# A change to a kernel

A Trainium2 kernel in raw Bass. Each change is traced through the code before it is run; then its result is given, and at the end why.

## The inputs

From the reference program:

~~~python
kernel_name = 'mk_flamingo_gated_d1_seqx_r4_9ecc74'
~~~

The reference program's inputs, by name, type and shape:

~~~text
x: float32 [16, 128, 512]
ctx_2048: float32 [16, 128, 512]
g_xattn: float32 [1]
g_ffn: float32 [1]
L0_xattn_Wq: float32 [128, 128]
L0_xattn_bq: float32 [128]
L0_xattn_Wk: float32 [128, 128]
L0_xattn_bk: float32 [128]
L0_xattn_Wv: float32 [128, 128]
L0_xattn_bv: float32 [128]
L0_xattn_Wo: float32 [128, 128]
L0_xattn_bo: float32 [128]
L0_ffn_gate_up_packed: int32 [2816, 64]
L0_ffn_gate_up_scales: float16 [4, 2816]
L0_ffn_down_packed: int32 [512, 176]
L0_ffn_down_scales: float16 [11, 512]
~~~

## The kernel

This version passes the check below. Parts that the changes do not touch are left out, as marked.

~~~python
from contextlib import ExitStack
import numpy as np
import concourse.bass as bass
from concourse import mybir
ALU = mybir.AluOpType
ACT = mybir.ActivationFunctionType
AXIS_X = mybir.AxisListType.X
F32 = mybir.dt.float32
F32R = mybir.dt.float32r
BF16 = mybir.dt.bfloat16
F16 = mybir.dt.float16
FP8E3 = mybir.dt.float8e3
U32 = mybir.dt.uint32
P = 128
B = 16
T = 512
HEADS = 8
KC = P // HEADS
ROT = KC // 2
KT = T // P
INNER = 1408
IT = INNER // P
GU = 2 * INNER // P
LN_EPS = 1e-5
RMS_EPS = 1e-6
SCORE_SCALE = KC ** -0.5
STACK = 64
PARTS = 3
# ... lines 29 to 34 stand in the diff
        ps = lambda name, shape, dt: ctx.enter_context(nc.psum_tensor(name, shape, dt))
        sem = lambda name: ctx.enter_context(nc.semaphore(name))
        gu_words, dn_words = GU * T // 8, KT * INNER // 8
        words = gu_words + dn_words
        packed = sb("packed", [P, words], U32)
        part_a = sb("part_a", [P, words], U32)
        part_b = sb("part_b", [P, words], U32)
        sign = sb("sign", [P, words], U32)
        gu_vals = sb("gu_vals", [P, GU, 2, T // 2], BF16)
        dn_vals = sb("dn_vals", [P, KT, 2, INNER // 2], BF16)
        gu_sc16 = sb("gu_sc16", [KT * GU, P], F16)
        dn_sc16 = sb("dn_sc16", [IT * KT, P], F16)
        gu_sc32 = sb("gu_sc32", [KT * GU, P], F32)
# ... lines 48 to 55 stand in the diff
        ident_in = sem("ident_in")
        bits = sem("bits")
# ... lines 58 to 160 stand in the diff
        sb = lambda name, shape, dt: ctx.enter_context(nc.sbuf_tensor(name, shape, dt))
# ... lines 162 to 172 stand in the diff
        stats = [sb(f"stats{p}", [P, 6], F32) for p in two]
# ... lines 174 to 185 stand in the diff
        stored = [sem(f"stored{p}") for p in two]
        consts = sem("consts")
        stat = sem("stat")
        dev = sem("dev")
# ... lines 190 to 192 left out
        biased = sem("biased")
        swapped = sem("swapped")
        cosine = sem("cosine")
        rotated = sem("rotated")
        heads = sem("heads1")
# ... lines 198 to 224 stand in the diff
                        sp.wait_ge(projected, b + 1)
                        load(b + 2, p)
                        sp.wait_ge(rests, 2 * b + 2)
                        sp.wait_ge(v_ready, b + 1)
                        store(b, p)
                for p in two:
                    b = B - 2 + p
                    sp.wait_ge(rests, 2 * b + 2)
                    sp.wait_ge(v_ready, b + 1)
                    store(b, p)
                for p in two:
                    sp.wait_ge(stored[p], STORES * (B // 2))
            def vector_step(dve, i, p, first):
# ... lines 238 to 241 left out
                dve.sem_inc(passed, 1)
                nc.vector.bn_aggr(moments[p][:], stats[p][:]).then_inc(stat, 1)
                dve.wait_ge(dev, b + 1)
                nc.vector.reciprocal(rstd[p][:, 1:2], rstd[p][:, 0:1]).then_inc(inv, 1)
                dve.wait_ge(inv, b + 1)
                nc.vector.tensor_scalar(xn[p][:], xt[p][:], moments[p][:, 0:1], rstd[p][:, 1:2], ALU.subtract,
# ... lines 248 to 261 stand in the diff
                nc.vector.tensor_tensor(vt[p][:, :, :, 0:KC],
# ... lines 263 to 281 stand in the diff
                vector_rotate(dve, 0, 1, True)
                vector_step(dve, 1, 1, False)
                with dve.Fori(1, B // 2 - 1) as i:
                    for p in two:
                        vector_rotate(dve, i, p, False)
                        vector_step(dve, i + 1, p, False)
                for p in two:
                    vector_rotate(dve, B // 2 - 1, p, False)
            def scalar_dev(act, i, p):
# ... lines 291 to 337 stand in the diff
                    for p in two:
                        pool_step(pool, i, p, False)
            def tensor_step(pe, i, p, first):
                b = i * 2 + p
# ... lines 342 to 358 stand in the diff
                    for p in two:
                        tensor_step(pe, i, p, False)
UNITS = 4
TILES = HEADS * KT
PER_SLOT = TILES // (UNITS * QUAD)
HALF_LOADS = 8
def score_tiles(unit, slot):
    ahead, n = (2, 0) if unit == UNITS - 1 else (1, unit + 1)
    first = (n * QUAD + slot) * PER_SLOT
    return ahead, list(range(first, first + PER_SLOT))
def attend(nc, d, keep):
    with ExitStack() as ctx:
        sb = lambda name, shape, dt: ctx.enter_context(nc.sbuf_tensor(name, shape, dt))
        ps = lambda name, shape, dt: ctx.enter_context(nc.psum_tensor(name, shape, dt))
        sem = lambda name: ctx.enter_context(nc.semaphore(name))
        two = range(2)
# ... lines 375 to 392 left out
        const_in = sem("const2_in")
# ... lines 394 to 407 left out
        passed = sem("passed2")
# ... lines 409 to 417 left out
        with nc.Block() as block:
# ... lines 419 to 447 left out
            def _(sp):
                sp.wait_ge(blank, 6)
                for q in two:
                    for j in range(QUAD):
                        rows = slice((q * QUAD + j) * KC, (q * QUAD + j + 1) * KC)
                        sp.dma_start(wo[q][2 * KC * j:2 * KC * j + KC, :], d["woT"][rows, :]).then_inc(const_in, 16)
                sp.dma_start(bias_o[:], d["bo"].rearrange("(p a) -> p a", a=1)).then_inc(const_in, 16)
                sp.dma_start(gate_in[:, 0:1], d["g_xattn"].rearrange("(a n) -> a n", a=1).to_broadcast([P, 1])).then_inc(const_in, 16)
                sp.dma_start(gate_in[:, 1:2], d["g_ffn"].rearrange("(a n) -> a n", a=1).to_broadcast([P, 1])).then_inc(const_in, 16)
                for b in two:
                    load_half(sp, b, b, 0)
                    load_half(sp, b, b, 1)
                    load_v(sp, b, b)
                load_max(sp, 0, 0)
                sync_step(sp, 0, 0, True, True)
                sync_step(sp, 1, 1, False, True)
                with sp.Fori(1, B // 2 - 1) as i:
                    for p in two:
                        sync_step(sp, i * 2 + p, p, False, True)
                sync_step(sp, B - 2, 0, False, False)
            def score(pe, b, p, tiles):
                rows = slice(0, MAX_ROW)
                for n in tiles:
                    head, qt = n // KT, n % KT
                    at = b * TILES + n
                    if n == 0:
                        pe.wait_ge(half_in[p][0], (b // 2 if isinstance(b, int) else (b - p) // 2) * 16 * HALF_LOADS + 16 * HALF_LOADS)
                    if n == TILES // 2:
                        pe.wait_ge(half_in[p][1], (b // 2 if isinstance(b, int) else (b - p) // 2) * 16 * HALF_LOADS + 16 * HALF_LOADS)
                    if not (isinstance(b, int) and at < 2):
                        pe.wait_ge(maxed, at - 1)
                    nc.tensor.matmul(s_ps[n % 2][:], q_stack[p][rows, head, qt * P:(qt + 1) * P],
                                     k_stack[p][rows, head // 2, :], start=True, stop=True).then_inc(scored, 1)
            def turn_max(pe, b, p, first):
# ... lines 482 to 484 left out
                nc.tensor.transpose(misc_ps[0:HEADS * KT, 0:P], row_max[p][:].rearrange("p h k -> p (h k)"),
                                    keep["ident"][:]).then_inc(max_turned, 1)
            def values(pe, b, p, half, part):
                quad = half // 2
                at = b * UNITS + half
                kt, cols = 2 * (half % 2) + part // 2, slice(T // 2 * (part % 2), T // 2 * (part % 2 + 1))
                if part == 0:
                    pe.wait_ge(expd, at * QUAD + QUAD)
                    if half == 0:
                        pe.wait_ge(v_in[p], (b // 2 if isinstance(b, int) else (b - p) // 2) * 16 + 16)
                    if half % 2 == 0 and not (isinstance(b, int) and b == 0 and quad == 0):
                        pe.wait_ge(pv_out, b * 2 + quad)
                for j in range(QUAD):
                    rows = slice(2 * KC * j, 2 * KC * (j + 1))
                    last = nc.tensor.matmul(pv_ps[rows, cols], v_ones[p][:, kt, quad * QUAD + j, :],
                                            probs[half % 2][:, j, part // 2, cols], start=(kt == 0 and part % 2 == 0),
                                            stop=(kt == KT - 1 and part % 2 == 1))
                if part == 3:
                    last.then_inc(pv_done, 1)
            def mix(pe, b, p):
                pe.wait_ge(quad_done, b * 2 + 2)
                pe.wait_ge(max_neg, B if isinstance(b, int) and b == B - 1 else b + 2)
                for q in two:
                    last = nc.tensor.matmul(misc_ps[:], wo[q][:], heads_out[q][:], start=(q == 0), stop=(q == 1))
                last.then_inc(mixed, 1)
            def tensor_step(pe, b, p, first, left):
                for unit in range(UNITS):
                    for slot in range(QUAD):
                        at = b * 16 + unit * QUAD + slot
# ... lines 514 to 517 left out
                        if unit == 0 and slot == 0:
                            pe.wait_ge(max_in[p], (b // 2 if isinstance(b, int) else (b - p) // 2) * 16 + 16)
                        if not (first and unit == 0 and slot < 2):
                            pe.wait_ge(expd, at - 1)
                        head = (unit // 2) * QUAD + slot
                        for k in range(2):
                            kt = 2 * (unit % 2) + k
                            mm = nc.tensor.matmul(st_ps[slot % 2][:, k, :], k_stack[p][:, head // 2, kt * P:(kt + 1) * P],
                                                  q_stack[p][:, head, :], start=True, stop=True)
                        mm.then_inc(st_done, 1)
                        if unit == UNITS - 1 and slot == 0 and left:
                            turn_max(pe, b + 1, 1 - p, first)
                        score(pe, b + ahead, (p + ahead) % 2, tiles[1:])
                        if unit:
# ... lines 532 to 538 stand in the diff
                pe.wait_ge(const_in, 16 * 11)
                score(pe, 0, 0, range(TILES))
                turn_max(pe, 0, 0, True)
                score(pe, 1, 1, range(TILES // UNITS))
                tensor_step(pe, 0, 0, True, 2)
                tensor_step(pe, 1, 1, False, 2)
                with pe.Fori(1, B // 2 - 1) as i:
                    for p in two:
                        tensor_step(pe, i * 2 + p, p, False, 2)
                tensor_step(pe, B - 2, 0, False, 1)
                tensor_step(pe, B - 1, 1, False, 0)
                for part in range(QUAD):
                    values(pe, B - 1, 1, UNITS - 1, part)
                mix(pe, B - 1, 1)
            def quad_out(act, b, quad):
# ... lines 554 to 556 left out
                nc.scalar.activation(sums_of[:], pv_ps[:], ACT.Copy).then_inc(pv_out, 1)
            def quad_inverse(act, b, quad):
# ... lines 559 to 561 left out
                nc.scalar.activation(scale_of[:], scale_of[:], ACT.Exp, scale=-1.0).then_inc(inverses, 1)
            def gate(act, b):
                act.wait_ge(mixed, b + 1)
                if not (isinstance(b, int) and b == 0):
                    act.wait_ge(x_ok, b)
                nc.scalar.activation(attn[:], misc_ps[:], ACT.Identity, bias=gate_bias[:], scale=keep["gates"][:, 0:1]).then_inc(attn_ok, 1)
            def scalar_step(act, b, p, first):
                for unit in range(UNITS):
                    done = (b - 1, 1) if unit == 1 else (b, 0)
                    for slot in range(QUAD):
                        if slot == 0 and unit % 2 and not (first and unit == 1):
                            quad_out(act, *done)
                        at = b * 16 + unit * QUAD + slot
                        act.wait_ge(st_done, at + 1)
                        if slot == 0 and not (first and unit < 2):
                            act.wait_ge(pv_done, b * UNITS + unit - 1)
# ... lines 578 to 584 stand in the diff
                act.wait_ge(const_in, 16 * 11)
                nc.scalar.activation(keep["gates"][:], gate_in[:], ACT.Tanh).then_inc(gated, 1)
                nc.scalar.preload_act_table_set("natural_log_exp_and_others")
                act.wait_ge(blank, 7)
                scalar_step(act, 0, 0, True)
                scalar_step(act, 1, 1, False)
                with act.Fori(1, B // 2) as i:
                    for p in two:
                        scalar_step(act, i * 2 + p, p, False)
                quad_out(act, B - 1, 1)
                quad_inverse(act, B - 1, 1)
                gate(act, B - 1)
            def maxima(dve, b, p, tiles):
                for n in tiles:
                    head, qt = n // KT, n % KT
# ... lines 600 to 604 left out
            def negate(dve, b, p):
                dve.wait_ge(max_turned, b + 1)
                if not (isinstance(b, int) and b < 2):
                    dve.wait_ge(max_in[p], (b // 2 if isinstance(b, int) else (b - p) // 2) * 16)
                nc.vector.tensor_scalar(neg_max[p][:], misc_ps[0:HEADS * KT, 0:P], -1.0, None, ALU.mult).then_inc(max_neg, 1)
            def quad_sums(dve, b, quad):
                dve.wait_ge(pv_out, b * 2 + quad + 1)
                dve.sem_inc(passed, 1)
                nc.vector.stream_shuffle(scale_of[:], sums_of[:], spread).then_inc(sums_up, 1)
            def quad_scale(dve, b, quad):
# ... lines 615 to 617 left out
                nc.vector.tensor_tensor(heads_out[quad][:], sums_of[:], scale_of[:], ALU.mult).then_inc(quad_done, 1)
# ... lines 619 to 633 left out
            def _(dve):
# ... lines 635 to 640 left out
                dve.wait_ge(const_in, 16 * 11)
# ... lines 642 to 667 left out
            def _(pool):
                for p in two:
                    load_x(pool, p, p)
                with pool.Fori(0, B // 2 - 1) as i:
                    for p in two:
                        residual(pool, i * 2 + p, p, i, True)
                for p in two:
                    residual(pool, B - 2 + p, p, B // 2 - 1, False)
def feed_forward(nc, d, keep):
    with ExitStack() as ctx:
        sb = lambda name, shape, dt: ctx.enter_context(nc.sbuf_tensor(name, shape, dt))
        ps = lambda name, shape, dt: ctx.enter_context(nc.psum_tensor(name, shape, dt))
        sem = lambda name: ctx.enter_context(nc.semaphore(name))
        two = range(2)
        groups = B // GROUP
        xg = [sb(f"xg{p}", [P, GROUP, T], F32) for p in two]
        xn = sb("xn_ffn", [P, GROUP, T], F32)
# ... lines 685 to 702 left out
        consts = sem("consts3")
# ... lines 704 to 707 left out
        turned = sem("turned3")
        heads = sem("heads3")
        rests = sem("rests3")
# ... lines 711 to 716 left out
        down = sem("down")
        squared = sem("squared")
        rooted = sem("rooted")
        scaled = sem("scaled3")
        y_ok = sem("y_ok")
        stored = [sem(f"stored3{p}") for p in two]
        with nc.Block() as block:
            @block.sync
            def _(sp):
                def load(g, p):
                    sp.dma_start(xg[p][:], keep["x_dram"][bass.ds(g * GROUP, GROUP)].rearrange("j p t -> p j t")).then_inc(xg_in[p], 16)
                def store(g, p):
                    sp.wait_ge(y_ok, g * GROUP + GROUP)
                    sp.dma_start(d["out"][bass.ds(g * GROUP, GROUP)].rearrange("j p t -> p j t"), y_out[p][:]).then_inc(stored[p], 16)
                for p in two:
                    load(p, p)
                with sp.Fori(0, groups // 2 - 1) as i:
                    for p in two:
                        g = i * 2 + p
                        store(g, p)
                        load(g + 2, p)
                for p in two:
                    store(groups - 2 + p, p)
                for p in two:
                    sp.wait_ge(stored[p], 16 * (groups // 2))
# ... lines 742 to 782 left out
            def _(dve):
                nc.vector.memset(eps[:, 0:1], LN_EPS).then_inc(consts, 1)
                nc.vector.memset(eps[:, 1:2], RMS_EPS).then_inc(consts, 1)
                normalise(dve, 0, 0, 0)
                vector_group(dve, 0, 0, False)
                vector_group(dve, 0, 1, False)
                if groups > 4:
                    with dve.Fori(1, groups // 2 - 1) as i:
                        for p in two:
                            vector_group(dve, i, p, False)
                vector_group(dve, groups // 2 - 1, 0, False)
                vector_group(dve, groups // 2 - 1, 1, True)
# ... lines 795 to 819 left out
            def _(act):
                act.wait_ge(consts, 2)
                deviations(act, 0)
                scalar_group(act, 0, False)
                with act.Fori(1, groups - 1) as g:
                    scalar_group(act, g, False)
                scalar_group(act, groups - 1, True)
            def gate_up(pe, g, t):
# ... lines 828 to 833 left out
                for half, col in ((0, t * P), (1, INNER + t * P)):
                    for k in range(KT):
                        head = keep["gu_head"][:, k, col:col + P]
                        nc.tensor.matmul(gu_ps[t % 2][:, half], head, x_head[:, k], start=(k == 0), stop=False)
                        nc.tensor.matmul(gu_ps[t % 2][:, half], head, x_rest[:, k], start=False, stop=False)
                    for k in range(KT):
                        last = nc.tensor.matmul(gu_ps[t % 2][:, half], keep["gu_rest"][:, k, col:col + P], x_bf16[:, k],
                                                start=False, stop=(k == KT - 1))
                last.then_inc(gu_done, 1)
            def project_down(pe, g, t, first):
                at = g * IT + t
                pe.wait_ge(h_heads, at + 1)
                pe.wait_ge(h_rests, at + 1)
                pe.wait_ge(h_bf16s, at + 1)
                if t == 0 and not first:
                    pe.wait_ge(y_ok, g * GROUP)
                for j in range(GROUP):
                    cols = slice(j * P, (j + 1) * P)
                    for n, (h, w) in enumerate(((h_head, "dn_head"), (h_rest, "dn_head"), (h_bf16, "dn_rest"))):
                        last = nc.tensor.matmul(y_ps[:, j, :], h[t % 2][:, cols], keep[w][:, t, :],
                                                start=(t == 0 and n == 0), stop=(t == IT - 1 and n == 2))
                last.then_inc(down, 1)
            def tensor_group(pe, g, first):
                pe.wait_ge(normed, g * GROUP + GROUP)
                if not first:
                    pe.wait_ge(hid_ok, g * IT)
                for k in range(KT):
                    for j in range(GROUP):
                        last = nc.tensor.transpose(gu_ps[k // 2][:, k % 2, j * P:(j + 1) * P], xn[:, j, k * P:(k + 1) * P],
                                                   keep["ident"][:])
                    last.then_inc(turned, 1)
# ... lines 865 to 870 left out
            def _(pe):
                tensor_group(pe, 0, True)
                with pe.Fori(1, groups) as g:
                    tensor_group(pe, g, False)
def build(nc, d):
    with ExitStack() as ctx:
        sb = lambda name, shape, dt: ctx.enter_context(nc.sbuf_tensor(name, shape, dt))
        keep = {
            "ident": sb("ident", [P, P], F32),
            "gates": sb("gates", [P, 2], F32),
            "gu_head": sb("gu_head", [P, KT, 2 * INNER], F32R),
            "gu_rest": sb("gu_rest", [P, KT, 2 * INNER], BF16),
            "dn_head": sb("dn_head", [P, IT, T], F32R),
            "dn_rest": sb("dn_rest", [P, IT, T], BF16),
            "qk_dram": nc.dram_tensor("qk_scratch", [B, 2, HEADS, 2, KC, T], F32).ap(),
            "v_dram": nc.dram_tensor("v_scratch", [B, P, KT * HEADS * 2 * KC], F32).ap(),
            "x_dram": nc.dram_tensor("x_scratch", [B, P, T], F32).ap(),
        }
        unpack_weights(nc, d, keep)
        project(nc, d, keep)
        attend(nc, d, keep)
        feed_forward(nc, d, keep)
def kernel(**inputs):
    import concourse.bacc as bacc
    from concourse.bass_utils import run_bass_kernel_spmd
    a = {k: np.ascontiguousarray(v) for k, v in inputs.items()}
# ... lines 897 to 912 stand in the diff
    d = {name: nc.dram_tensor(name + "_dram", v.shape, mybir.dt.from_np(v.dtype), kind="ExternalInput").ap()
         for name, v in arrays.items()}
    d["out"] = nc.dram_tensor("out_dram", (B, P, T), F32, kind="ExternalOutput").ap()
# ... lines 916 to 918 left out
~~~

## The check

Each version is built for the chip and then run in the instruction-level simulator with its race detector on. The run must end, and the outputs must be finite and agree with the reference within bounds. A version can fail by a data race, a semaphore race, a deadlock, NaN or inf, wrong values, a read of memory that it has not written, or a refusal by the build. The simulator fills memory that was never written with NaN and refuses most reads of bytes that still belong to an earlier tile.

## Change 1, to the kernel above

~~~diff
--- before.py
+++ after.py
@@ -29,6 +29,8 @@
 MAX_ROW = P - 1
 QUAD = 4
 GROUP = 4
+AHEAD = 4
+TILES_W = GU + KT * -(-IT // KT)
 def unpack_weights(nc, d, keep):
     with ExitStack() as ctx:
         sb = lambda name, shape, dt: ctx.enter_context(nc.sbuf_tensor(name, shape, dt))
@@ -48,8 +50,8 @@
         dn_sc32 = sb("dn_sc32", [IT * KT, P], F32)
         gu_sc = sb("gu_sc", [P, KT, GU], F32)
         dn_sc = sb("dn_sc", [P, IT, KT], F32)
-        wtile = [sb(f"wtile{p}", [P, T], F32) for p in range(2)]
-        wt_ps = [ps(f"wt_ps{p}", [P, KT, P], F32) for p in range(2)]
+        wtile = [sb(f"wtile{p}", [P, T], F32) for p in range(AHEAD)]
+        wt_ps = [ps(f"wt_ps{p}", [P, KT, P], F32) for p in range(AHEAD)]
         sc_ps = ps("sc_ps", [P, KT * GU + IT * KT], F32)
         packed_in = sem("packed_in")
         scales_in = sem("scales_in")
@@ -58,103 +60,139 @@
         scales_f32 = sem("scales_f32")
         scales_t = sem("scales_t")
         scales_ok = sem("scales_ok")
-        vals_ok = sem("vals_ok")
-        scaled = sem("scaled")
+        gu_ok = sem("gu_ok")
+        dn_ok = sem("dn_ok")
+        scaled = [sem("scaled_even"), sem("scaled_odd")]
         turned = sem("turned")
         heads = sem("heads")
         rests = sem("rests")
         chunks = [(t, g0, min(KT, IT - g0)) for t in range(KT) for g0 in range(0, IT, KT)]
+        half = gu_words // 2
+        pieces = (slice(0, half), slice(half, gu_words), slice(gu_words, words))
+        LOOPED = GU // AHEAD
+        def source(t):
+            if isinstance(t, int) and t >= GU:
+                row, g0, groups = chunks[t - GU]
+                return groups, [dn_vals[:, row, o, g0 * 64:(g0 + groups) * 64] for o in range(2)], dn_sc[:, g0:g0 + groups, row]
+            return (KT, [gu_vals[:, bass.ds(t, 1), o, :].rearrange("p a c -> p (a c)") for o in range(2)],
+                    gu_sc[:, :, bass.ds(t, 1)].rearrange("p g a -> p (g a)"))
+        def place(kind, t):
+            if isinstance(t, int) and t >= GU:
+                row, g0, groups = chunks[t - GU]
+                return keep["dn_" + kind][:, g0:g0 + groups, row * P:(row + 1) * P]
+            return keep["gu_" + kind][:, :, bass.ds(t * P, P)]
+        def scale_tile(tensor_tensor, t, p):
+            groups, vals, scales = source(t)
+            for odd in range(2):
+                out = wtile[p][:, 0:groups * P].rearrange("p (g c two) -> p g c two", g=groups, two=2)[:, :, :, odd]
+                last = tensor_tensor(out, vals[odd].rearrange("p (g c) -> p g c", g=groups),
+                                     scales.unsqueeze(2).to_broadcast([P, groups, P // 2]), ALU.mult)
+            last.then_inc(scaled[p % 2], 1)
         with nc.Block() as block:
             @block.sync
             def _(sp):
-                sp.dma_start(packed[:, 0:gu_words].rearrange("p (t w) -> p t w", t=GU),
-                             d["gate_up_packed"].rearrange("(t p) w -> p t w", p=P)).then_inc(packed_in, 16)
-                sp.dma_start(packed[:, gu_words:words].rearrange("p (t w) -> p t w", t=KT),
-                             d["down_packed"].rearrange("(t p) w -> p t w", p=P)).then_inc(packed_in, 16)
+                for n in range(2):
+                    rows = slice(n * INNER, (n + 1) * INNER)
+                    sp.dma_start(packed[:, pieces[n]].rearrange("p (t w) -> p t w", t=IT),
+                                 d["gate_up_packed"][rows, :].rearrange("(t p) w -> p t w", p=P)).then_inc(packed_in, 16)
                 sp.dma_start(gu_sc16[:], d["gate_up_scales"].rearrange("g (t o) -> (g t) o", o=P)).then_inc(scales_in, 16)
                 sp.dma_start(dn_sc16[:], d["down_scales"].rearrange("g (t o) -> (g t) o", o=P)).then_inc(scales_in, 16)
+                sp.dma_start(packed[:, pieces[2]].rearrange("p (t w) -> p t w", t=KT),
+                             d["down_packed"].rearrange("(t p) w -> p t w", p=P)).then_inc(packed_in, 16)
                 sp.dma_start(keep["ident"][:], d["ident"]).then_inc(ident_in, 16)
             @block.vector
             def _(dve):
-                dve.wait_ge(packed_in, 32)
-                nc.vector.tensor_scalar(part_a[:], packed[:], 0x07070707, 3, ALU.bitwise_and,
-                                        ALU.logical_shift_left).then_inc(bits, 1)
-                nc.vector.tensor_scalar(sign[:], packed[:], 0x08080808, 4, ALU.bitwise_and,
-                                        ALU.logical_shift_left).then_inc(bits, 1)
-                nc.vector.tensor_scalar(part_b[:], packed[:], 0x70707070, 1, ALU.bitwise_and,
-                                        ALU.logical_shift_right).then_inc(bits, 1)
-                dve.wait_ge(bits, 3)
-                nc.vector.tensor_tensor(part_a[:], part_a[:], sign[:], ALU.bitwise_or).then_inc(bits, 1)
-                nc.vector.tensor_scalar(packed[:], packed[:], 0x80808080, None, ALU.bitwise_and).then_inc(bits, 1)
-                dve.wait_ge(bits, 5)
-                nc.vector.tensor_tensor(part_b[:], part_b[:], packed[:], ALU.bitwise_or).then_inc(bits, 1)
+                for n, w in enumerate(pieces):
+                    dve.wait_ge(packed_in, 16 * n + 16 if n == 0 else 48)
+                    nc.vector.tensor_scalar(part_a[:, w], packed[:, w], 0x07070707, 3, ALU.bitwise_and,
+                                            ALU.logical_shift_left).then_inc(bits, 1)
+                    nc.vector.tensor_scalar(sign[:, w], packed[:, w], 0x08080808, 4, ALU.bitwise_and,
+                                            ALU.logical_shift_left).then_inc(bits, 1)
+                    nc.vector.tensor_scalar(part_b[:, w], packed[:, w], 0x70707070, 1, ALU.bitwise_and,
+                                            ALU.logical_shift_right).then_inc(bits, 1)
+                    dve.wait_ge(bits, 6 * n + 3)
+                    nc.vector.tensor_tensor(part_a[:, w], part_a[:, w], sign[:, w], ALU.bitwise_or).then_inc(bits, 1)
+                    nc.vector.tensor_scalar(packed[:, w], packed[:, w], 0x80808080, None, ALU.bitwise_and).then_inc(bits, 1)
+                    dve.wait_ge(bits, 6 * n + 5)
+                    nc.vector.tensor_tensor(part_b[:, w], part_b[:, w], packed[:, w], ALU.bitwise_or).then_inc(bits, 1)
+                dve.wait_ge(scales_t, 2)
+                nc.vector.tensor_copy(gu_sc[:].rearrange("p g t -> p (g t)"), sc_ps[:, 0:KT * GU]).then_inc(scales_ok, 1)
+                nc.vector.tensor_copy(dn_sc[:].rearrange("p g t -> p (g t)"), sc_ps[:, KT * GU:]).then_inc(scales_ok, 1)
+                dve.wait_ge(bits, 18)
+                for odd, part in ((0, part_a), (1, part_b)):
+                    by = part[:, pieces[2]].bitcast(FP8E3)
+                    nc.vector.tensor_copy(dn_vals[:, :, odd, :], by.rearrange("p (t c) -> p t c", t=KT)).then_inc(dn_ok, 1)
+                def step(t, p):
+                    dve.wait_ge(heads, t + 1)
+                    nc.vector.tensor_tensor(place("rest", t), wt_ps[p][:, 0:source(t)[0], :], place("head", t).bitcast(F32),
+                                            ALU.subtract).then_inc(rests, 1)
+                    if p % 2 == 0 and not (isinstance(t, int) and t + 2 >= TILES_W):
+                        scale_tile(nc.vector.tensor_tensor, t + 2, (p + 2) % AHEAD)
                 dve.wait_ge(scales_ok, 2)
-                def scale_tile(buf, vals, scales, groups):
-                    for odd in range(2):
-                        out = buf[:, 0:groups * P].rearrange("p (g c two) -> p g c two", g=groups, two=2)[:, :, :, odd]
-                        last = nc.vector.tensor_tensor(
-                            out, vals[odd].rearrange("p (g c) -> p g c", g=groups),
-                            scales.unsqueeze(2).to_broadcast([P, groups, P // 2]), ALU.mult)
-                    last.then_inc(scaled, 1)
-                def rest_tile(rest, head, tile_ps):
-                    nc.vector.tensor_tensor(rest, tile_ps, head.bitcast(F32), ALU.subtract).then_inc(rests, 1)
-                dve.wait_ge(vals_ok, 4)
-                with dve.Fori(0, GU // 2) as i:
-                    for p in range(2):
-                        t = i * 2 + p
-                        scale_tile(wtile[p], [gu_vals[:, bass.ds(t, 1), o, :].rearrange("p a c -> p (a c)") for o in range(2)],
-                                   gu_sc[:, :, bass.ds(t, 1)].rearrange("p g a -> p (g a)"), KT)
-                        dve.wait_ge(heads, t + 1)
-                        rest_tile(keep["gu_rest"][:, :, bass.ds(t * P, P)], keep["gu_head"][:, :, bass.ds(t * P, P)],
-                                  wt_ps[p][:])
-                for n, (t, g0, groups) in enumerate(chunks):
-                    p, at = n % 2, GU + n
-                    scale_tile(wtile[p], [dn_vals[:, t, o, g0 * 64:(g0 + groups) * 64] for o in range(2)],
-                               dn_sc[:, g0:g0 + groups, t], groups)
-                    dve.wait_ge(heads, at + 1)
-                    rest_tile(keep["dn_rest"][:, g0:g0 + groups, t * P:(t + 1) * P],
-                              keep["dn_head"][:, g0:g0 + groups, t * P:(t + 1) * P], wt_ps[p][:, 0:groups, :])
+                dve.wait_ge(gu_ok, 4)
+                dve.wait_ge(dn_ok, 2)
+                scale_tile(nc.vector.tensor_tensor, 0, 0)
+                with dve.Fori(0, LOOPED) as i:
+                    for p in range(AHEAD):
+                        step(i * AHEAD + p, p)
+                for t in range(LOOPED * AHEAD, TILES_W):
+                    step(t, t % AHEAD)
+            @block.gpsimd
+            def _(pool):
+                def step(t, p):
+                    if not (isinstance(t, int) and t < AHEAD):
+                        pool.wait_ge(turned, t - AHEAD + 1)
+                    scale_tile(nc.gpsimd.tensor_tensor, t, p)
+                pool.wait_ge(scales_ok, 2)
+                pool.wait_ge(gu_ok, 4)
+                pool.wait_ge(dn_ok, 2)
+                for p in range(1, AHEAD, 2):
+                    step(p, p)
+                with pool.Fori(1, LOOPED) as i:
+                    for p in range(1, AHEAD, 2):
+                        step(i * AHEAD + p, p)
+                for t in range(LOOPED * AHEAD + 1, TILES_W, 2):
+                    step(t, t % AHEAD)
             @block.scalar
             def _(act):
                 act.wait_ge(scales_in, 32)
                 nc.scalar.activation(gu_sc32[:], gu_sc16[:], ACT.Copy, scale=4.0).then_inc(scales_f32, 1)
                 nc.scalar.activation(dn_sc32[:], dn_sc16[:], ACT.Copy, scale=4.0).then_inc(scales_f32, 1)
-                act.wait_ge(scales_t, 2)
-                nc.scalar.activation(gu_sc[:].rearrange("p g t -> p (g t)"), sc_ps[:, 0:KT * GU], ACT.Copy).then_inc(scales_ok, 1)
-                nc.scalar.activation(dn_sc[:].rearrange("p g t -> p (g t)"), sc_ps[:, KT * GU:], ACT.Copy).then_inc(scales_ok, 1)
-                for odd, part, need in ((0, part_a, 4), (1, part_b, 6)):
-                    act.wait_ge(bits, need)
-                    by = part[:].bitcast(FP8E3)
-                    nc.scalar.activation(gu_vals[:, :, odd, :], by[:, 0:4 * gu_words].rearrange("p (t c) -> p t c", t=GU),
-                                         ACT.Copy).then_inc(vals_ok, 1)
-                    nc.scalar.activation(dn_vals[:, :, odd, :], by[:, 4 * gu_words:].rearrange("p (t c) -> p t c", t=KT),
-                                         ACT.Copy).then_inc(vals_ok, 1)
-                with act.Fori(0, GU // 2) as i:
-                    for p in range(2):
-                        t = i * 2 + p
-                        act.wait_ge(turned, t + 1)
-                        nc.scalar.activation(keep["gu_head"][:, :, bass.ds(t * P, P)], wt_ps[p][:], ACT.Copy).then_inc(heads, 1)
-                for n, (t, g0, groups) in enumerate(chunks):
-                    act.wait_ge(turned, GU + n + 1)
-                    nc.scalar.activation(keep["dn_head"][:, g0:g0 + groups, t * P:(t + 1) * P],
-                                         wt_ps[n % 2][:, 0:groups, :], ACT.Copy).then_inc(heads, 1)
+                for n in range(2):
+                    rows = slice(n * IT, (n + 1) * IT)
+                    for odd, part, need in ((0, part_a, 4), (1, part_b, 6)):
+                        act.wait_ge(bits, 6 * n + need)
+                        by = part[:, pieces[n]].bitcast(FP8E3)
+                        nc.scalar.activation(gu_vals[:, rows, odd, :], by.rearrange("p (t c) -> p t c", t=IT),
+                                             ACT.Copy).then_inc(gu_ok, 1)
+                def step(t, p):
+                    act.wait_ge(turned, t + 1)
+                    nc.scalar.activation(place("head", t), wt_ps[p][:, 0:source(t)[0], :], ACT.Copy).then_inc(heads, 1)
+                with act.Fori(0, LOOPED) as i:
+                    for p in range(AHEAD):
+                        step(i * AHEAD + p, p)
+                for t in range(LOOPED * AHEAD, TILES_W):
+                    step(t, t % AHEAD)
             @block.tensor
             def _(pe):
                 pe.wait_ge(ident_in, 16)
                 pe.wait_ge(scales_f32, 2)
                 nc.tensor.transpose(sc_ps[:, 0:KT * GU], gu_sc32[:], keep["ident"][0:KT * GU, 0:KT * GU]).then_inc(scales_t, 1)
                 nc.tensor.transpose(sc_ps[:, KT * GU:], dn_sc32[:], keep["ident"][0:IT * KT, 0:IT * KT]).then_inc(scales_t, 1)
-                def turn(p, groups):
-                    for k in range(groups):
+                def step(t, p, nth):
+                    pe.wait_ge(scaled[p % 2], nth + 1)
+                    if not (isinstance(t, int) and t < AHEAD):
+                        pe.wait_ge(rests, t - AHEAD + 1)
+                    for k in range(source(t)[0]):
                         last = nc.tensor.transpose(wt_ps[p][:, k, :], wtile[p][:, k * P:(k + 1) * P], keep["ident"][:])
                     last.then_inc(turned, 1)
-                with pe.Fori(0, GU // 2) as i:
-                    for p in range(2):
-                        pe.wait_ge(scaled, i * 2 + p + 1)
-                        turn(p, KT)
-                for n, (t, g0, groups) in enumerate(chunks):
-                    pe.wait_ge(scaled, GU + n + 1)
-                    turn(n % 2, groups)
+                for p in range(AHEAD):
+                    step(p, p, p // 2)
+                with pe.Fori(1, LOOPED) as i:
+                    for p in range(AHEAD):
+                        step(i * AHEAD + p, p, i * (AHEAD // 2) + p // 2)
+                for t in range(LOOPED * AHEAD, TILES_W):
+                    step(t, t % AHEAD, t // 2)
 STORES = 16 * 5
 def project(nc, d, keep):
     with ExitStack() as ctx:
@@ -162,11 +200,13 @@
         ps = lambda name, shape, dt: ctx.enter_context(nc.psum_tensor(name, shape, dt))
         sem = lambda name: ctx.enter_context(nc.semaphore(name))
         wq, wk, wv = (sb(n, [P, P], F32) for n in ("wq", "wk", "wv"))
-        bias_q, bias_qs, bias_k = (sb(n, [P, 1], F32) for n in ("bias_q", "bias_qs", "bias_k"))
+        bias = sb("qk_bias", [P, 2], F32)
+        scale = sb("qk_scale", [P, 1], F32)
         bias_v = sb("bias_v", [P, P], F32)
         eps = sb("ln_eps", [P, 1], F32)
         cos, sin = sb("cos", [P, T], F32), sb("sin", [P, T], F32)
         two = range(2)
+        halves = (slice(0, P // 2), slice(P // 2, P))
         xt = [sb(f"xt{p}", [P, T], F32) for p in two]
         ct = [sb(f"ct{p}", [P, T], F32) for p in two]
         xn = [sb(f"xn{p}", [P, T], F32) for p in two]
@@ -174,12 +214,12 @@
         moments = [sb(f"moments{p}", [P, 2], F32) for p in two]
         rstd = [sb(f"rstd{p}", [P, 2], F32) for p in two]
         proj = [sb(f"proj{p}", [P, 2, T], F32) for p in two]
-        swap = [sb(f"swap{p}", [P, 2, T], F32) for p in two]
-        by_cos = [sb(f"by_cos{p}", [P, 2, T], F32) for p in two]
+        swap = [sb(f"swap{p}", [P, T], F32) for p in two]
+        by_cos = [sb(f"by_cos{p}", [P, T], F32) for p in two]
         split = [sb(f"split{p}", [P, 2, 2, T], F32R) for p in two]
         vt = [sb(f"vt{p}", [P, KT, HEADS, 2 * KC], F32) for p in two]
-        q_ps = [ps(f"q_ps{p}", [P, T], F32) for p in two]
-        k_ps = [ps(f"k_ps{p}", [P, T], F32) for p in two]
+        rot_ps = [ps(f"rot_ps{p}", [P, T], F32) for p in two]
+        pass_ps = [ps(f"pass_ps{p}", [P, T], F32) for p in two]
         v_ps = [ps(f"v_ps{p}", [P, T], F32) for p in two]
         const_in = sem("const_in")
         loaded = [sem(f"loaded{p}") for p in two]
@@ -198,27 +238,25 @@
         rests = sem("rests1")
         passed = sem("passed1")
         v_ready = sem("v_ready")
-        partner = [(i // KC) * KC + ((i % KC + ROT // 2) % ROT if i % KC < ROT else i % KC) for i in range(32)]
+        partner = [(i // ROT) * ROT + (i + ROT // 2) % ROT for i in range(32)]
         with nc.Block() as block:
             @block.sync
             def _(sp):
-                for out, name in ((wq, "wqT"), (wk, "wkT"), (wv, "wvT"), (cos, "cos"), (sin, "sin")):
-                    sp.dma_start(out[:], d[name]).then_inc(const_in, 16)
-                sp.dma_start(bias_q[:], d["bq"].rearrange("(p a) -> p a", a=1)).then_inc(const_in, 16)
-                sp.dma_start(bias_k[:], d["bk"].rearrange("(p a) -> p a", a=1)).then_inc(const_in, 16)
-                sp.dma_start(bias_v[:], d["bv"].rearrange("(a n) -> a n", a=1).to_broadcast([P, P])).then_inc(const_in, 16)
                 def load(b, p):
                     sp.dma_start(xt[p][:], d["x"][bass.ds(b, 1)].rearrange("a p t -> (a p) t")).then_inc(loaded[p], 16)
                     sp.dma_start(ct[p][:], d["ctx"][bass.ds(b, 1)].rearrange("a p t -> (a p) t")).then_inc(loaded[p], 16)
                 def store(b, p):
                     for w in two:
+                        rows = keep["qk_dram"][bass.ds(b, 1), :, :, :, w * ROT:(w + 1) * ROT].rearrange("a q h s c t -> s (a q h) c t")
                         for s in two:
-                            sp.dma_start(keep["qk_dram"][bass.ds(b, 1), w, :, s].rearrange("a h c t -> (a h) c t"),
-                                         split[p][:, w, s].bitcast(F32)).then_inc(stored[p], 16)
+                            sp.dma_start(rows[s], split[p][:, w, s].bitcast(F32)).then_inc(stored[p], 16)
                     sp.dma_start(keep["v_dram"][bass.ds(b, 1)].rearrange("a p t -> (a p) t"),
                                  vt[p][:].rearrange("p k h c -> p (k h c)")).then_inc(stored[p], 16)
                 for p in two:
                     load(p, p)
+                for out, name in ((wq, "wqT"), (wk, "wkT"), (wv, "wvT"), (bias, "qk_bias"), (cos, "cos"), (sin, "sin")):
+                    sp.dma_start(out[:], d[name]).then_inc(const_in, 16)
+                sp.dma_start(bias_v[:], d["bv"].rearrange("(a n) -> a n", a=1).to_broadcast([P, P])).then_inc(const_in, 16)
                 with sp.Fori(0, B // 2 - 1) as i:
                     for p in two:
                         b = i * 2 + p
@@ -248,14 +286,13 @@
                                         ALU.mult).then_inc(normed, 1)
             def vector_rotate(dve, i, p, first):
                 b = i * 2 + p
-                for w in two:
-                    dve.wait_ge(biased, b * 2 + w + 1)
-                    if not first:
-                        dve.wait_ge(rests, b * 2 - 4 + w + 1)
-                    dve.sem_inc(passed, 1)
-                    nc.vector.stream_shuffle(swap[p][:, w], proj[p][:, w], partner).then_inc(swapped, 1)
-                    dve.wait_ge(swapped, b * 4 + 2 * w + 1)
-                    nc.vector.tensor_tensor(swap[p][:, w], swap[p][:, w], sin[:], ALU.mult).then_inc(swapped, 1)
+                dve.wait_ge(biased, b * 2 + 1)
+                if not first:
+                    dve.wait_ge(rests, b * 2 - 2)
+                dve.sem_inc(passed, 1)
+                nc.vector.stream_shuffle(swap[p][:], proj[p][:, 0], partner).then_inc(swapped, 1)
+                dve.wait_ge(swapped, b * 2 + 1)
+                nc.vector.tensor_tensor(swap[p][:], swap[p][:], sin[:], ALU.mult).then_inc(swapped, 1)
                 dve.wait_ge(projected, b + 1)
                 if not first:
                     dve.wait_ge(stored[p], i * STORES)
@@ -263,19 +300,20 @@
                                         v_ps[p][:].rearrange("p (k h c) -> p k h c", k=KT, c=KC),
                                         bias_v[:].rearrange("p (h c) -> p h c", c=KC).unsqueeze(1).to_broadcast([P, KT, HEADS, KC]),
                                         ALU.add).then_inc(v_ready, 1)
-                for w in two:
-                    dve.wait_ge(swapped, b * 4 + 2 * w + 2)
-                    dve.wait_ge(cosine, b * 2 + w + 1)
-                    nc.vector.tensor_tensor(swap[p][:, w], swap[p][:, w], by_cos[p][:, w], ALU.add).then_inc(rotated, 1)
+                dve.wait_ge(swapped, b * 2 + 2)
+                dve.wait_ge(cosine, b + 1)
+                nc.vector.tensor_tensor(swap[p][:], swap[p][:], by_cos[p][:], ALU.add).then_inc(rotated, 1)
             @block.vector
             def _(dve):
-                dve.wait_ge(const_in, 16 * 8)
-                nc.vector.tensor_scalar(bias_qs[:], bias_q[:], SCORE_SCALE, None, ALU.mult).then_inc(consts, 1)
                 nc.vector.memset(eps[:], LN_EPS).then_inc(consts, 1)
+                nc.vector.memset(scale[halves[0], :], SCORE_SCALE).then_inc(consts, 1)
+                nc.vector.memset(scale[halves[1], :], 1.0).then_inc(consts, 1)
                 for p in two:
                     nc.vector.memset(vt[p][:], 1.0).then_inc(consts, 1)
-                dve.wait_ge(consts, 4)
+                dve.wait_ge(consts, 5)
                 vector_step(dve, 0, 0, True)
+                dve.wait_ge(const_in, 16 * 7)
+                nc.vector.tensor_scalar(bias[:], bias[:], scale[:], None, ALU.mult).then_inc(consts, 1)
                 vector_step(dve, 0, 1, True)
                 vector_rotate(dve, 0, 0, True)
                 vector_step(dve, 1, 0, False)
@@ -291,47 +329,54 @@
                 b = i * 2 + p
                 act.wait_ge(stat, b * 2 + 2)
                 nc.scalar.activation(rstd[p][:, 0:1], moments[p][:, 1:2], ACT.Sqrt, bias=eps[:]).then_inc(dev, 1)
-            def scalar_split(act, i, p, first):
+            def scalar_bias(act, i, p, first):
                 b = i * 2 + p
                 act.wait_ge(projected, b + 1)
+                nc.scalar.activation(proj[p][:, 0], rot_ps[p][:], ACT.Identity, bias=bias[:, 0:1], scale=scale[:]).then_inc(biased, 1)
                 if not first:
-                    act.wait_ge(cosine, b * 2 - 2)
-                nc.scalar.activation(proj[p][:, 0], q_ps[p][:], ACT.Identity, bias=bias_qs[:], scale=SCORE_SCALE).then_inc(biased, 1)
-                nc.scalar.activation(proj[p][:, 1], k_ps[p][:], ACT.Identity, bias=bias_k[:]).then_inc(biased, 1)
-                for w in two:
-                    act.wait_ge(rotated, b * 2 + w + 1)
-                    if not first:
-                        act.wait_ge(stored[p], i * STORES)
-                    nc.scalar.activation(split[p][:, w, 0], swap[p][:, w], ACT.Copy).then_inc(heads, 1)
+                    act.wait_ge(rests, b * 2 - 3)
+                nc.scalar.activation(proj[p][:, 1], pass_ps[p][:], ACT.Identity, bias=bias[:, 1:2], scale=scale[:]).then_inc(biased, 1)
+                if not first:
+                    act.wait_ge(stored[p], i * STORES)
+                nc.scalar.activation(split[p][:, 1, 0], pass_ps[p][:], ACT.Identity, bias=bias[:, 1:2], scale=scale[:]).then_inc(heads, 1)
+            def scalar_split(act, i, p):
+                act.wait_ge(rotated, i * 2 + p + 1)
+                nc.scalar.activation(split[p][:, 0, 0], swap[p][:], ACT.Copy).then_inc(heads, 1)
             @block.scalar
             def _(act):
-                act.wait_ge(consts, 2)
+                act.wait_ge(consts, 3)
                 scalar_dev(act, 0, 0)
                 scalar_dev(act, 0, 1)
-                scalar_split(act, 0, 0, True)
+                act.wait_ge(consts, 6)
+                scalar_bias(act, 0, 0, True)
+                scalar_split(act, 0, 0)
                 scalar_dev(act, 1, 0)
-                scalar_split(act, 0, 1, True)
+                scalar_bias(act, 0, 1, True)
+                scalar_split(act, 0, 1)
                 scalar_dev(act, 1, 1)
                 with act.Fori(1, B // 2 - 1) as i:
                     for p in two:
-                        scalar_split(act, i, p, False)
+                        scalar_bias(act, i, p, False)
+                        scalar_split(act, i, p)
                         scalar_dev(act, i + 1, p)
                 for p in two:
-                    scalar_split(act, B // 2 - 1, p, False)
+                    scalar_bias(act, B // 2 - 1, p, False)
+                    scalar_split(act, B // 2 - 1, p)
             def pool_step(pool, i, p, first):
                 b = i * 2 + p
-                for w in two:
-                    pool.wait_ge(biased, b * 2 + w + 1)
-                    nc.gpsimd.tensor_tensor(by_cos[p][:, w], proj[p][:, w], cos[:], ALU.mult).then_inc(cosine, 1)
-                for w in two:
-                    pool.wait_ge(heads, b * 2 + w + 1)
-                    if not first:
-                        pool.wait_ge(stored[p], i * STORES)
-                    nc.gpsimd.tensor_tensor(split[p][:, w, 1], swap[p][:, w], split[p][:, w, 0].bitcast(F32),
-                                            ALU.subtract).then_inc(rests, 1)
+                pool.wait_ge(biased, b * 2 + 1)
+                nc.gpsimd.tensor_tensor(by_cos[p][:], proj[p][:, 0], cos[:], ALU.mult).then_inc(cosine, 1)
+                pool.wait_ge(heads, b * 2 + 1)
+                if not first:
+                    pool.wait_ge(stored[p], i * STORES)
+                nc.gpsimd.tensor_tensor(split[p][:, 1, 1], proj[p][:, 1], split[p][:, 1, 0].bitcast(F32),
+                                        ALU.subtract).then_inc(rests, 1)
+                pool.wait_ge(heads, b * 2 + 2)
+                nc.gpsimd.tensor_tensor(split[p][:, 0, 1], swap[p][:], split[p][:, 0, 0].bitcast(F32),
+                                        ALU.subtract).then_inc(rests, 1)
             @block.gpsimd
             def _(pool):
-                pool.wait_ge(const_in, 16 * 8)
+                pool.wait_ge(const_in, 16 * 7)
                 for p in two:
                     pool_step(pool, 0, p, True)
                 with pool.Fori(1, B // 2) as i:
@@ -342,17 +387,18 @@
                 pe.wait_ge(normed, b + 1)
                 pe.wait_ge(loaded[p], i * 32 + 32)
                 if not first:
-                    pe.wait_ge(biased, b * 2 - 2)
+                    pe.wait_ge(heads, b * 2 - 3)
                     pe.wait_ge(v_ready, b - 1)
-                nc.tensor.matmul(q_ps[p][:], wq[:], xn[p][:], start=True, stop=True)
-                nc.tensor.matmul(k_ps[p][:], wk[:], ct[p][:], start=True, stop=True)
+                for out, channels in ((rot_ps, halves[0]), (pass_ps, halves[1])):
+                    for rows, w, x in ((halves[0], wq, xn), (halves[1], wk, ct)):
+                        nc.tensor.matmul(out[p][rows], w[:, channels], x[p][:], start=True, stop=True)
                 for k in range(KT):
                     last = nc.tensor.matmul(v_ps[p][:, k * P:(k + 1) * P], ct[p][:, k * P:(k + 1) * P], wv[:],
                                             start=True, stop=True)
                 last.then_inc(projected, 1)
             @block.tensor
             def _(pe):
-                pe.wait_ge(const_in, 16 * 8)
+                pe.wait_ge(const_in, 16 * 7)
                 for p in two:
                     tensor_step(pe, 0, p, True)
                 with pe.Fori(1, B // 2) as i:
@@ -532,7 +578,7 @@
                             values(pe, b, p, unit - 1, slot)
                         elif not first:
                             values(pe, b - 1, 1 - p, UNITS - 1, slot)
-                        if unit == 2 and slot == 2 and not first:
+                        if unit == 2 and slot == 1 and not first:
                             mix(pe, b - 1, 1 - p)
             @block.tensor
             def _(pe):
@@ -578,7 +624,7 @@
                         nc.scalar.activation(probs[unit % 2][:, slot], st_ps[slot % 2][:], ACT.Exp).then_inc(expd, 1)
                         if slot == 2 and unit % 2 and not (first and unit == 1):
                             quad_inverse(act, *done)
-                        if slot == 0 and unit == 3 and not first:
+                        if slot == 2 and unit == 2 and not first:
                             gate(act, b - 1)
             @block.scalar
             def _(act):
@@ -897,16 +943,17 @@
     theta = (1.0 / np.float32(10000.0) ** (np.arange(0, ROT, 2, dtype=np.float32) / np.float32(ROT))).astype(np.float32)
     angle = np.arange(T, dtype=np.float32)[None, :] * np.concatenate([theta, theta])[:, None]
     turn = np.concatenate([-np.ones(ROT // 2, np.float32), np.ones(ROT // 2, np.float32)])[:, None]
-    cos = np.concatenate([np.cos(angle), np.ones((KC - ROT, T), np.float32)])
-    sin = np.concatenate([np.sin(angle) * turn, np.zeros((KC - ROT, T), np.float32)])
+    cos, sin = np.cos(angle), np.sin(angle) * turn
+    order = np.arange(P).reshape(HEADS, 2, ROT).transpose(1, 0, 2).reshape(P)
+    bq, bk = (a[n][order].reshape(2, P // 2) for n in ("L0_xattn_bq", "L0_xattn_bk"))
     arrays = {
         "x": a["x"], "ctx": a["ctx_2048"], "g_xattn": a["g_xattn"], "g_ffn": a["g_ffn"],
-        "wqT": np.ascontiguousarray(a["L0_xattn_Wq"].T), "wkT": np.ascontiguousarray(a["L0_xattn_Wk"].T),
+        "wqT": np.ascontiguousarray(a["L0_xattn_Wq"][order].T), "wkT": np.ascontiguousarray(a["L0_xattn_Wk"][order].T),
         "wvT": np.ascontiguousarray(a["L0_xattn_Wv"].T), "woT": np.ascontiguousarray(a["L0_xattn_Wo"].T),
-        "bq": a["L0_xattn_bq"], "bk": a["L0_xattn_bk"], "bv": a["L0_xattn_bv"], "bo": a["L0_xattn_bo"],
+        "qk_bias": np.ascontiguousarray(np.concatenate([bq, bk], axis=1).T), "bv": a["L0_xattn_bv"], "bo": a["L0_xattn_bo"],
         "gate_up_packed": a["L0_ffn_gate_up_packed"].view(np.uint32), "gate_up_scales": a["L0_ffn_gate_up_scales"],
         "down_packed": a["L0_ffn_down_packed"].view(np.uint32), "down_scales": a["L0_ffn_down_scales"],
-        "cos": np.tile(cos, (HEADS, 1)).astype(np.float32), "sin": np.tile(sin, (HEADS, 1)).astype(np.float32),
+        "cos": np.tile(cos, (2 * HEADS, 1)).astype(np.float32), "sin": np.tile(sin, (2 * HEADS, 1)).astype(np.float32),
         "ident": np.eye(P, dtype=np.float32),
     }
     nc = bacc.Bacc("TRN2", target_bir_lowering=False, num_devices=1)
~~~

### Trace

1. The hunks, in order.
- Constants: `AHEAD = 4`, `TILES_W = GU + KT * -(-IT // KT)` = 22 + 4*3 = 34.
- Unpack buffers: `wtile` and `wt_ps` go from 2 to 4.
- Unpack body: `vals_ok` becomes `gu_ok`/`dn_ok`; `scaled` becomes a pair; packed weights arrive in three DMAs on `packed_in`; bit work goes piece by piece; odd tiles are scaled on GpSimd; scale copies and `dn_vals` move to VectorE.
- Project: merged `bias`, new `scale`, halved `swap`/`by_cos`, `rot_ps`/`pass_ps`, new `partner`, new store pattern, new counts on `biased`, `swapped`, `cosine`, `rotated`, `heads`, `rests`, `consts`, and `const_in` at 7.
- Attend: `mix` moves to unit 2 slot 1, `gate` to unit 2 slot 2.
- Host: channel `order`, `qk_bias`, `cos`/`sin` tables.

2. Space. Each `wt_ps` is 4*128*4 = 2048 bytes, one bank; four plus `sc_ps` (132*4 = 528 bytes) take five of eight banks. `wtile` grows by 4 KiB, a small growth.

3. Pieces. `gu_words` = 22*512/8 = 1408 and `half` = 704 = 11*64. A piece bitcast to fp8 is 2816 = 11*256 elements, matching `gu_vals[:, rows, odd, :]` of 11 by 256. The row slices are `n * INNER` = 1408 rows = 11 tiles. Shapes agree.

4. Arrival of the pieces. SP issues `packed[:, pieces[0]]`, then `packed[:, pieces[1]]`, then two scale loads, then `packed[:, pieces[2]]`. The three packed loads all carry `.then_inc(packed_in, 16)`, with no SP wait between them. VectorE runs `dve.wait_ge(packed_in, 16 * n + 16 if n == 0 else 48)`: 16 at n = 0, 48 at n = 1 and 2. Does 16 prove that piece 0 landed? A total of 16 can be 10 engine completions of DMA 0 plus 6 of DMA 1, or all 16 from DMA 1. The Trainium skill's page on DMA bandwidth and descriptors says that completion is not FIFO per issuing engine, and that two DMAs in flight on one semaphore let an early wait pass before the first has fully landed. The next instruction reads `packed[:, w]` of piece 0 at once. Nothing else orders it: no other wait precedes it on VectorE in this block. The wait at 48 is the full total and is sound; the wait at 16 is not. This stays open as a fault. In the printed passing code, `packed_in` was waited only at its full 32.

5. Bits. Piece n adds three increments, waits `6 * n + 3`, adds two, waits `6 * n + 5`, adds one. Totals 6, 12, 18. The in-place clear of `packed` follows the wait at 6n+3, after `part_b` has read it. ScalarE needs 4/6 and 10/12; `dn_vals` copies wait 18. `dn_ok` reaches 2 and `gu_ok` 4, as waited. Only VectorE increments `bits`.

6. Tile pipeline. Even tiles come from VectorE on `scaled[0]`, odd ones from GpSimd on `scaled[1]`. First: VectorE scales tile 0; step 0 waits `heads` 1, writes rest 0, scales tile 2 in `wtile[2]`. Middle: t = 18, p = 2 scales tile 20 into `wtile[0]`; `heads` >= 19 implies `turned` >= 19, so tile 16's transposes are done. Last loop t = 19; then 20 scales 22 through the `chunks` branch into `wtile[2]`; t = 32 skips since 34 >= 34. GpSimd does 1, 3, then 5..19, then 21..33, with `turned` >= t-3 covering tile t-4. PE waits `nth + 1` with nth = t//2 (t = 19: 4*2+1 = 9) and `rests` >= t-3, which covers both readers of the bank. GpSimd touches only SBUF. No cycle appears.

7. Project, layout. `order` lists the first eight channels of every head, then the other eight. The q product lands on partitions 0-63 and k on 64-127 of each bank, both legal 64-aligned column positions. `partner` adds 4 modulo 8 within eight rows, which is the old rotation. `cos` is 8 rows tiled 16 times = 128. `qk_bias` is 128 by 2: column 0 the rotated channels, column 1 the rest, q above k. The store's `(a q h) c` order is q*64 + h*8 + c, the same partition order. The q stride is eight h strides, so the merge is regular. Five stores still make `STORES` = 80.

8. Project, waits at b = 2. ScalarE rewrites `proj[0][:, 1]` after `rests` >= 1, the first GpSimd rest of b = 0, its reader. PE rewrites `pass_ps[0]` after `heads` >= 1, the `split` activation of b = 0. VectorE rewrites `swap[0]` after `rests` >= 2, the second rest of b = 0. `proj[0][:, 0]` was read by the shuffle ahead of `v_ready` 1 and by the cosine product ahead of `rotated` 1, both already waited through PE and ScalarE. `split` waits `stored` at 80. At b = 15, `rests` 28 and `heads` 27 follow the same formulas and cover b = 13.

9. Constants. Five memsets bring `consts` to 5; the bias multiply waits `const_in` 112, seven DMAs, and makes 6. ScalarE serves `scalar_dev(0, 0)` before needing 6, and `scalar_dev(0, 1)` waits for `stat` from a vector step placed after the multiply; ScalarE's wait at 6 comes after that, so no cycle. `scale` is written in both halves before use.

10. Attend. At batch b, `mix(b-1)` needs `quad_done` 2b and `max_neg` b+1. The quad inverse for (b-1, 1) is issued by ScalarE at unit 1 slot 2. `mix` sits after `st_done` of unit 2 slot 1, and `gate` after the exp of unit 2 slot 2, so `mixed` b does not depend on that gate. `gate` moves earlier, before the `misc_ps` rewrite by `turn_max` at unit 3 slot 0. The VectorE step order and the start of `turn_max` are left out, so this is closed only as far as printed.

11. Weighing. Layout, tile recycling and counts hold in the printed lines. The fault of step 4 is met first, in the opening VectorE wait of the kernel: threshold 16 on `packed_in` can be met by increments of a DMA other than the one it guards. The read of `packed` behind it is unordered as well, but the ambiguous wait itself is the nearer description. The remaining doubt is whether the detector treats loads of one issuing queue as completing in order. The forecast is a semaphore race on `packed_in`.

Verdict before the run: it fails with a semaphore race (chance of passing: 27 in 100).

### Result

The version failed with a semaphore race.

~~~text
SemaphoreRace: DVE (I-61) waits for semaphore $100 packed_in >= 16, which can be met by SP (I-52) (incremented it to 16) and also by SP (I-56) (incremented it to 48): on hardware the wait may pass after either.
~~~

## Trying a fix

Step 4 found it: VectorE's wait (I-61) for `packed_in` >= 16 guards piece 0, yet SP's I-52 (to 16) or I-56 (to 48) may meet it. Each piece needs its own completion count, so three semaphores serve, and the early start on piece 0 stays.

~~~diff
--- before.py
+++ after.py
@@ -54,5 +54,5 @@
         wt_ps = [ps(f"wt_ps{p}", [P, KT, P], F32) for p in range(AHEAD)]
         sc_ps = ps("sc_ps", [P, KT * GU + IT * KT], F32)
-        packed_in = sem("packed_in")
+        packed_in = [sem(f"packed_in{n}") for n in range(3)]
         scales_in = sem("scales_in")
         ident_in = sem("ident_in")
@@ -95,14 +95,14 @@
                     rows = slice(n * INNER, (n + 1) * INNER)
                     sp.dma_start(packed[:, pieces[n]].rearrange("p (t w) -> p t w", t=IT),
-                                 d["gate_up_packed"][rows, :].rearrange("(t p) w -> p t w", p=P)).then_inc(packed_in, 16)
+                                 d["gate_up_packed"][rows, :].rearrange("(t p) w -> p t w", p=P)).then_inc(packed_in[n], 16)
                 sp.dma_start(gu_sc16[:], d["gate_up_scales"].rearrange("g (t o) -> (g t) o", o=P)).then_inc(scales_in, 16)
                 sp.dma_start(dn_sc16[:], d["down_scales"].rearrange("g (t o) -> (g t) o", o=P)).then_inc(scales_in, 16)
                 sp.dma_start(packed[:, pieces[2]].rearrange("p (t w) -> p t w", t=KT),
-                             d["down_packed"].rearrange("(t p) w -> p t w", p=P)).then_inc(packed_in, 16)
+                             d["down_packed"].rearrange("(t p) w -> p t w", p=P)).then_inc(packed_in[2], 16)
                 sp.dma_start(keep["ident"][:], d["ident"]).then_inc(ident_in, 16)
             @block.vector
             def _(dve):
                 for n, w in enumerate(pieces):
-                    dve.wait_ge(packed_in, 16 * n + 16 if n == 0 else 48)
+                    dve.wait_ge(packed_in[n], 16)
                     nc.vector.tensor_scalar(part_a[:, w], packed[:, w], 0x07070707, 3, ALU.bitwise_and,
                                             ALU.logical_shift_left).then_inc(bits, 1)
~~~

Each load now owns one semaphore, and 16 is its full count, so each wait proves exactly the piece that VectorE reads next. All three loads are still waited for. The patch takes two more semaphores and no memory. The other printed DMA waits use full totals. What remains is a fault hidden behind the first, most likely in the moved `mix` and `gate`, whose VectorE order is partly left out. A pass is likely. Chance of passing: 88 in 100.

The patched version passed the check.

The run confirms the cure: the race on `packed_in` is gone, and the check passes with the change otherwise whole; the version was not run on a chip. Nothing is over-ordered: piece 1 now waits for its own load alone, where 48 also held it for piece 2. The try said that each piece needs its own completion count, which is stricter than the rule: pieces 1 and 2 could have shared one semaphore waited at its full 32. The printed code shows no other wait to mend. The forecast's doubt about `mix` and `gate` was a guess at left-out lines; no run tested that hunk alone.

## Why change 1 failed

The rule that decides the case is on the Trainium skill's page on DMA bandwidth and descriptors: up to 16 engines finish a DMA independently, so a partial total of several loads in flight does not in general prove that any one of them has landed. Eight engines done with both gate/up loads already give 16 while eight shares of piece 0 are missing. The old kernel's wait for the full total of its two loads protected these reads. A chip could be harmed too: the page reports stale reads from this pattern in one test program on trn2.

The trace in hindsight. Step 4 decided it. One claim in it is false: "or all 16 from DMA 1". Both loads have 128 partitions as their slowest dimension, so each uses all 16 engines. By the skill page an engine's increment lands only after its earlier writes, so each engine posts DMA 0's increment before DMA 1's. With those two loads the extreme at 16 is eight and eight; the other example, 10 plus 6, stands. The result settles step 11's doubt: the detector does not treat one issuing queue's loads as completing in order. Step 10 rested partly on left-out lines. The patched version keeps the pipeline, project and attend changes, so the check found no fault in them.

To carry over. When a load is split so that compute can start on the first piece, check each wait on the shared DMA semaphore: a threshold below the total of all loads that may be in flight on it does not safely show that one piece has landed. Give the piece that is waited for alone its own semaphore, wait for the full total, or issue the later loads only after that wait.
